# A change to a kernel

A Trainium2 kernel in raw Bass for eight cores. Each change is traced through the code before it is run; then its result is given, and at the end why.

## The inputs

From the reference program:

~~~python
kernel_name = 'mk_prb_d1_jaxref_2048_6394d0'
~~~

The reference program's inputs, by name, type and shape, before any split over the cores:

~~~text
L0_attn_x: float32 [8, 2048, 2048]
L0_attn_Wq: float32 [2048, 2048]
L0_attn_Wk: float32 [2048, 2048]
L0_attn_Wv: float32 [2048, 2048]
L0_attn_Wo: float32 [2048, 2048]
L0_ffn_ln1_w: float32 [2048]
L0_ffn_ln2_w: float32 [2048]
L0_ffn_Wq: float32 [2048, 2048]
L0_ffn_Wk: float32 [2048, 2048]
L0_ffn_Wv: float32 [2048, 2048]
L0_ffn_Wo: float32 [2048, 2048]
L0_ffn_A: float32 [2048, 16]
L0_ffn_B: float32 [16, 8192]
L0_ffn_W_in_base: float32 [8192, 2048]
L0_ffn_W_up_base: float32 [8192, 2048]
L0_ffn_W_down: float32 [2048, 8192]
~~~

## The kernel

This version passes the check below. Parts that the changes do not touch are left out, as marked.

~~~python
import numpy as np
import ml_dtypes
from contextlib import ExitStack
import concourse.bass as bass
import concourse.mybir as mybir
from concourse.bass_utils import run_bass_kernel_spmd
F32 = mybir.dt.float32
BF16 = mybir.dt.bfloat16
U8 = mybir.dt.uint8
AF = mybir.ActivationFunctionType
ALU = mybir.AluOpType
AX = mybir.AxisListType
D = 2048
NT = 2048
H = 16
HD = 128
FF = 8192
NJ = D // 128
NTB = NT // 512
NFC = FF // 128
RSQ_HD = float(1.0 / np.sqrt(HD))
KB = 1024
ONES_PAIR = float(np.array([0x3F803F80], np.uint32).view(np.float32)[0])
def _tile_lhsT(wT, bm=128, bk=128):
    K, M = wT.shape
    return np.ascontiguousarray(
        wT.reshape(K // bk, bk, M // bm, bm).transpose(2, 1, 0, 3).reshape(M // bm, bk, (K // bk) * bm))
def host_prep(inputs):
    f = np.float32
    g = {}
    def t_of(key):
        return np.ascontiguousarray(np.asarray(inputs[key], f).T)
    for nm, key in [("wq1t", "L0_attn_Wq"), ("wk1t", "L0_attn_Wk"), ("wo1t", "L0_attn_Wo"),
                    ("wq2t", "L0_ffn_Wq"), ("wk2t", "L0_ffn_Wk"),
                    ("wint", "L0_ffn_W_in_base"), ("wupt", "L0_ffn_W_up_base"),
                    ("wdnt", "L0_ffn_W_down")]:
        g[nm] = _tile_lhsT(t_of(key))
    g["wv1t"] = _tile_lhsT(t_of("L0_attn_Wv"), bm=256)
    g["wo2t"] = _tile_lhsT(np.asarray(inputs["L0_ffn_Wo"], f))
    g["wv2t"] = np.ascontiguousarray(np.asarray(inputs["L0_ffn_Wv"], f).reshape(H, 128, D))
    A = np.asarray(inputs["L0_ffn_A"], f)
    g["a_t"] = np.ascontiguousarray(A.reshape(NJ, 128, 16).transpose(1, 0, 2).reshape(128, NJ * 16))
    b4 = np.zeros((4, 32, FF), f)
    b4[:, 0:16, :] = np.asarray(inputs["L0_ffn_B"], f)
    g["b_t"] = b4.reshape(128, FF)
    g["ln1t"] = np.ascontiguousarray(np.asarray(inputs["L0_ffn_ln1_w"], f).reshape(NJ, 128).T)
    g["ln2t"] = np.ascontiguousarray(np.asarray(inputs["L0_ffn_ln2_w"], f).reshape(NJ, 128).T)
    half = HD // 2
    theta = 10000.0 ** (-np.arange(half, dtype=np.float64) * 2.0 / HD)
    ang = np.arange(NT, dtype=np.float64)[None, :] * theta[:, None]
    g["ropec"] = np.ascontiguousarray(np.concatenate([np.cos(ang), np.cos(ang)], axis=0).astype(f))
    g["ropes"] = np.ascontiguousarray(np.concatenate([np.sin(ang), -np.sin(ang)], axis=0).astype(f))
    i = np.arange(128)
    g["trim"] = (i[:, None] <= i[None, :]).astype(f).astype(ml_dtypes.bfloat16)
    g["ident"] = np.eye(128, dtype=f).astype(ml_dtypes.bfloat16)
    x = np.asarray(inputs["L0_attn_x"], f)
    xs = [(np.ascontiguousarray(x[c]), np.ascontiguousarray(x[c].T)) for c in range(x.shape[0])]
    return g, xs
class Once:
    def __init__(self, e):
        self.e = e
        self.seen = {}
    def wait_ge(self, sem, value):
        if self.seen.get(sem.name, 0) < value:
            self.e.wait_ge(sem, value)
            self.seen[sem.name] = value
def col0(qb, t):
    return max(0, t - 4 * qb) * 128
class Plan:
    def __init__(self):
        self.tiles = [(h, qb, t) for h in range(H) for qb in range(NTB) for t in range(4 * qb + 4)]
        self.nt = len(self.tiles)
        self.bank, self.prev, self.user = {}, {}, {}
        self.pj, self.rope, self.vev, self.fold, self.xt = {}, {}, {}, {}, {}
        self.ev2, self.nm = {}, {}
        self.ring, self.at = [5, 6, 7], 0
        self.weights = self.weight_order()
        self.slot, self.wval, self.loads = {}, {}, {}
        self.next_load = 0
        self.first_attention()
        self.second_attention()
    def last_tile(self, h):
        return 40 * h + 39
    def weight_order(self):
        o = [("q1", 0), ("k1", 0), ("v1", 0, 0), ("v1", 0, 1)]
        for h in range(H):
            if h + 1 < H:
                o += [("q1", h + 1), ("k1", h + 1)]
                if (h + 1) % 2 == 0:
                    o += [("v1", (h + 1) // 2, 0), ("v1", (h + 1) // 2, 1)]
            for g in ([h - 1] if h else []) + ([h] if h == H - 1 else []):
                o += [("wo2", g), ("wv2", g)]
        o += [("wo1", ic) for ic in range(16)]
        for h in range(H):
            o += [("q2", h), ("k2", h)]
        return o
    def load(self, slot, after=None):
        if self.next_load < len(self.weights):
            name = self.weights[self.next_load]
            self.next_load += 1
            self.slot[name] = slot
            self.wval[name] = 16 * (1 + sum(1 for n in self.loads.values() if n == slot))
            self.loads[name] = slot
            if after is not None:
                self.frees.setdefault(after, []).append(name)
    def take(self, key, bank=None):
        if bank is None:
            bank = self.ring[self.at % len(self.ring)]
            self.at += 1
        self.bank[key] = bank
        self.prev[key] = self.user.get(bank)
        self.user[bank] = key
    def group(self, key):
        self.take(key)
        self.pj[key] = len(self.pj) + 1
        kind = key[0]
        for kinds, table in ((("q", "k"), self.rope), (("v",), self.vev), (("woa", "wva"), self.fold),
                             (("wo1",), self.xt), (("q2", "k2"), self.ev2)):
            if kind in kinds:
                table[key] = len(table) + 1
    def first_attention(self):
        self.frees = {}
        for s in range(4):
            self.load(s)
        for what, key in LN_ORDER:
            if what == "turn":
                for u in range(2):
                    self.take(("turn", key, u), 2 * (key % 2) + u)
            elif what == "first":
                self.group(key)
        for w, key in ((("q1", 0), ("q", 0, 3)), (("k1", 0), ("k", 0, 3)),
                       (("v1", 0, 0), ("v", 0, 7)), (("v1", 0, 1), ("v", 0, 7))):
            self.load(self.slot[w], key)
        self.steps1 = [([], [], []) for _ in range(self.nt + LAG)]
        queue = []
        def pump(budget, out):
            while budget > 0 and queue:
                key, j, cost = queue.pop(0)
                if j == 0:
                    self.group(key)
                out.append((key, j))
                if j == self.length(key) - 1:
                    self.release_first(key)
                budget -= cost
        for i, (pre, mid, post) in enumerate(self.steps1):
            if i < self.nt:
                h, qb, t = self.tiles[i]
                if t == 0 and qb == 0:
                    pump(1e9, pre)
                    if h + 1 < H:
                        queue += self.fill_first(h + 1)
                        rate = (272 if (h + 1) % 2 == 0 else 142) / 40
                    else:
                        rate = 106 / 40
                    for g in ([h - 1] if h else []) + ([h] if h == H - 1 else []):
                        queue += [(("woa", g), j, 0.4) for j in range(NJ)]
                        queue += [(("wva", g), j, 0.4) for j in range(NJ)]
                if i == self.rows_step:
                    for ic in range(3):
                        queue += [(("wo1", ic, 0), j, 1.0) for j in range(H)]
                self.take(("qk", i), i % 2)
            pump(rate * 0.5, mid)
            if i >= LAG:
                h, qb, t = self.tiles[i - LAG]
                if t == 0:
                    self.take(("sv", h, qb), 2 + (h * 4 + qb) % 2)
                    self.take(("dn", h, qb), 4)
            pump(rate * 0.5, post)
        pump(1e9, self.steps1[-1][2])
        self.ring, self.at = list(range(8)), 0
        for ic in range(16):
            for tb in range(1 if ic < 3 else 0, NTB):
                self.group(("wo1", ic, tb))
            self.load(self.slot["wo1", ic], ("wo1", ic, 3))
        for pr in range(8):
            self.take(("vp", pr))
        self.load(4, ("vp", 7))
        self.load(5, ("vp", 7))
    rows_step = 40 * (H - 1) + 4 + 3
    def fill_first(self, h):
        out = [((w, h, tb), j, 1.0) for w in "qk" for tb in range(NTB) for j in range(NJ)]
        if h % 2 == 0:
            out += [(("v", h, pr), j, 0.5) for pr in range(8) for j in range(2 * NJ)]
        return out
    def length(self, key):
        return 2 * NJ if key[0] == "v" else NJ
    def weight_of(self, key):
        return {"q": "q1", "k": "k1", "woa": "wo2", "wva": "wv2"}.get(key[0], key[0]), key[1]
    def release_first(self, key):
        kind = key[0]
        if kind in ("q", "k") and key[2] == 3 or kind in ("woa", "wva"):
            self.load(self.slot[self.weight_of(key)], key)
        if kind == "v" and key[2] == 7:
            for s in range(2):
                self.load(self.slot["v1", key[1] // 2, s], key)
    def second_attention(self):
        self.before2 = []
        self.steps2 = [([], [], []) for _ in range(self.nt + LAG)]
        self.rest2 = [[] for _ in range(self.nt + LAG)]
        queue = self.fill_second(0)
        def pump(budget, out):
            while budget > 0 and queue:
                key, j, cost = queue.pop(0)
                if j == 0 and key[0] in ("q2", "k2"):
                    self.group(key)
                if key[0] == "nm":
                    self.take(key)
                    self.nm[key] = len(self.nm) + 1
                out.append((key, j))
                if key[0] in ("q2", "k2") and key[2] == 3 and j == NJ - 1:
                    self.load(self.slot[key[0], key[1]], key)
                budget -= cost
        pump(1e9, self.before2)
        self.ring = [5, 6, 7]
        loads = adds = 0
        early = [(kind, jc) for jc in range(8) for kind in ("b11", "b22", "hc")]
        late = [(kind, jc) for jc in range(8) for kind in ("he", "b12")]
        for i, (pre, mid, post) in enumerate(self.steps2):
            if i < self.nt:
                h, qb, t = self.tiles[i]
                if t == 0 and qb == 0:
                    pump(1e9, pre)
                    if h + 1 < H:
                        queue += self.fill_second(h + 1)
                if i % 5 == 0 and h < 9:
                    if loads < 64:
                        self.rest2[i].append(("load", loads))
                        loads += 1
                    if loads - adds == 2 or loads == 64 and adds < 64 and self.rest2[i] == []:
                        self.rest2[i].append(("add", adds))
                        adds += 1
                if h == 8 and qb == 1 and t == 0:
                    self.rest2[i].append(("rows", 0))
                if h >= 9 and i % 8 == 0 and early:
                    self.rest2[i].append(("piece", early.pop(0)))
                if h == H - 1 and i % 2 == 1 and late:
                    self.rest2[i].append(("piece", late.pop(0)))
                if i == self.nt - 16:
                    self.rest2[i].append(("sums", 0))
                self.take(("qk2", i), QKB2[i % 3])
            pump(138 / 40 * 0.5, mid)
            if i >= LAG:
                h, qb, t = self.tiles[i - LAG]
                if t == 0:
                    self.take(("sv2", h, qb), 2 + (h * 4 + qb) % 2)
            pump(138 / 40 * 0.5, post)
        pump(1e9, self.steps2[-1][2])
        assert not early and not late and adds == 64 and not queue
    def fill_second(self, h):
        out, pend = [], []
        for w in ("q2", "k2"):
            for tb in range(NTB):
                for j in range(NJ):
                    out.append(((w, h, tb), j, 1.0))
                    if j == 8 and len(pend) > 1:
                        out.append((("nm", h, pend.pop(0)), 0, 1.0))
                pend.append((0 if w == "q2" else 4) + tb)
        out += [(("nm", h, c), 0, 1.0) for c in pend]
        return out + [(("nend", h), 0, 0.0)]
def ffn_jobs():
    for hf in range(2):
        for ch in range(2):
            for p in range(16):
                yield "gate", hf, ch, p
                yield "up", hf, ch, p
            for ic in range(16):
                yield "down", hf, ch, ic
JOBS = list(ffn_jobs())
PAIR_JOBS = [n for n, job in enumerate(JOBS) if job[0] != "down"]
PAIR_NO = {n: k for k, n in enumerate(PAIR_JOBS)}
DOWN_NO = {n: k for k, n in enumerate(n for n, job in enumerate(JOBS) if job[0] == "down")}
NR = 3
def layernorm_order():
    for t in range(NT // 128):
        yield "norm", t
        if t:
            yield from turned(t - 1)
    yield from turned(NT // 128 - 1)
def turned(t):
    yield "turn", t
    if t % 2 == 0 and t:
        yield "first", ("v", 0, t // 2 - 1)
    if t % 4 == 0 and t:
        yield "first", ("q", 0, t // 4 - 1)
    if t % 4 == 1 and t > 1:
        yield "first", ("k", 0, t // 4 - 1)
    if t == NT // 128 - 1:
        yield from [("first", ("v", 0, 7)), ("first", ("q", 0, 3)), ("first", ("k", 0, 3))]
LN_ORDER = list(layernorm_order())
LAG = 3
QKB2 = (0, 1, 4)
SEMS = (
    "tri idn ln1 ln2 rc rs at const x0 x1 x2 x3 x4 x5 w0 w1 w2 w3 w4 w5 "
    "bn bnv std nrm turn rows rowa r0 r1 r2 xn xo0 xo1 xo2 xo3 "
    "pj rope vev fold qk sq pwa pwd msk sv arm rec p0 p1 p2 arep xt xd0 xd1 xd2 xd3 h1 "
    "vpm vpz vp vpe pj2 ev2 qsq nm nr nfd nfa qk2 ex msk2 sv2 rec2 mod rx0 rx1 rb0 rb1 res "
    "rh0 rh1 xi0 xi1 xp0 xp1 xp2 xp3 xp4 xp5 xp6 xp7 h2 m2z bb0 bb1 th ths thl lin m2 "
    "fw0 fw1 fw2 fs fp sn fv sg gu dn ob ob0 ob1 ob2 ob3 ob4 ob5"
).split()
def build():
    nc = bass.Bass("TRN2", target_bir_lowering=False)
    din = {}
    def dram_in(name, shape, dt=F32):
        din[name] = nc.dram_tensor(name, list(shape), dt, kind="ExternalInput").ap()
        return din[name]
    xN = dram_in("xnat", [NT, D])
    xT = dram_in("xt", [D, NT])
    for n, shape in [
        ("wq1t", [16, 128, 2048]), ("wk1t", [16, 128, 2048]), ("wv1t", [8, 128, 4096]),
        ("wo1t", [16, 128, 2048]), ("wq2t", [16, 128, 2048]), ("wk2t", [16, 128, 2048]),
        ("wo2t", [16, 128, 2048]), ("wv2t", [16, 128, 2048]),
        ("wint", [NFC, 128, 2048]), ("wupt", [NFC, 128, 2048]), ("wdnt", [16, 128, 8192]),
        ("a_t", [128, 256]), ("b_t", [128, FF]), ("ln1t", [128, NJ]), ("ln2t", [128, NJ]),
        ("ropec", [128, NT]), ("ropes", [128, NT]),
    ]:
        dram_in(n, shape)
    dram_in("trim", [128, 128], BF16)
    dram_in("ident", [128, 128], BF16)
    outT = nc.dram_tensor("outt", [D, NT], F32, kind="ExternalOutput").ap()
    xn_sp = nc.dram_tensor("xn_sp", [NJ, 128, NT], BF16, kind="Internal").ap()
    rows_sp = nc.dram_tensor("rows_sp", [3, NT], F32, kind="Internal").ap()
    base_sp = nc.dram_tensor("base_sp", [NJ, NTB, 128, 512], F32, kind="Internal").ap()
    th_sp = nc.dram_tensor("th_sp", [16, 1024], F32, kind="Internal").ap()
    def weight_src(name):
        k = name[0]
        if k == "v1":
            return din["wv1t"][name[1]][:, name[2] * 2048:(name[2] + 1) * 2048]
        return din[{"q1": "wq1t", "k1": "wk1t", "wo1": "wo1t", "q2": "wq2t", "k2": "wk2t",
                    "wo2": "wo2t", "wv2": "wv2t"}[k]][name[1]]
    plan = Plan()
    tiles, NTL = plan.tiles, plan.nt
    with ExitStack() as ctx:
        NW = 6
        O_XN, O_AO, O_W = 0, 64 * KB, 128 * KB
        O_C = O_W + NW * 4 * KB
        O_A = O_C + 2 * KB
        O_B = O_A + 32 * KB
        TOTAL = O_B + 21 * KB
        start = (nc.sbuf_base + 31) // 32 * 32
        ctx.enter_context(nc.sbuf_tensor("arena", [128, TOTAL], U8))
        def at(name, cols, dt, off, rows=128):
            return nc.alloc_sbuf_tensor_at(name, [rows, cols], dt, offset=start + off)
        XNALL = at("xn", NJ * 2048, BF16, O_XN)
        XN = [XNALL[:, j * 2048:(j + 1) * 2048] for j in range(NJ)]
        AO = [at(f"ao{j}", 2048, BF16, O_AO + j * 4 * KB) for j in range(H)]
        W = [at(f"w{j}", 2048, BF16, O_W + j * 4 * KB) for j in range(NW)]
        c = O_C
        TRI = at("tri", 128, BF16, c)
        ONES = at("ones", 128, BF16, c + 256)
        AT = at("at", 368, BF16, c + 512)
        LN1 = at("ln1s", NJ, F32, c + 1248)
        LN2 = at("ln2s", NJ, F32, c + 1312)
        WOA = at("woa", 256, BF16, c + 1376)
        NMX = at("nmax", 8, F32, c + 1888)
        NEGB = at("negb", H, F32, c + 1920)
        ROPEC = at("ropec_s", 2048, F32, O_A)
        ROPES = at("ropes_s", 2048, F32, O_A + 8 * KB)
        T1 = [at(f"tr{i}", 512, F32, O_A + (16 + 2 * i) * KB) for i in range(2)]
        V = [at(f"v{i}", 2048, BF16, O_A + (20 + 4 * i) * KB) for i in range(3)]
        K1 = [at(f"k{i}", 2048, BF16, O_B + 4 * i * KB) for i in range(2)]
        S4 = [at(f"sa{i}", 512, BF16, O_B + (8 + i) * KB) for i in range(5)]
        Z = [at(f"z{i}", 512, F32, O_B + (13 + 2 * i) * KB) for i in range(3)]
        ARM = at("arm", 512, F32, O_B + 19 * KB)
        XF = [at(f"xf{i}", 2048, F32, O_AO + 8 * i * KB) for i in range(6)]
        XM = [at(f"xm{i}", 2048, BF16, O_AO + (48 + 4 * i) * KB) for i in range(3)]
        c = O_AO + 60 * KB
        IDENT = at("ident_s", 128, BF16, c)
        BNS = [at(f"bns{i}", 24, F32, c + 256 + 96 * i) for i in range(2)]
        MV = at("mv", 32, F32, c + 448)
        VE = at("ve", 16, F32, c + 576)
        NM = at("nm", 16, F32, c + 640)
        RS = at("rs16", 16, F32, c + 704)
        NB = at("nb16", 16, F32, c + 768)
        MR = at("mr16", 16, F32, c + 832)
        RSH16 = at("rsh16", 16, F32, c + 896)
        Q0 = at("q0", 2048, BF16, O_W + 5 * 4 * KB)
        RSHREP = at("rshrep", 2048, F32, O_A)
        MREP = at("mrep", 2048, F32, O_A + 8 * KB)
        WVA = at("wva", 4096, BF16, O_W + 16 * KB)
        AREP = at("arep", 2048, F32, O_A + 24 * KB)
        XT = [at(f"xt{i}", 512, F32, O_B + 2 * i * KB) for i in range(4)]
        RX = [at(f"rx{i}", 512, F32, O_A + (16 + 2 * i) * KB) for i in range(2)]
        RB = [at(f"rb{i}", 512, F32, O_A + (20 + 2 * i) * KB) for i in range(2)]
        VP = at("vp", 16 * 1024 + 128, BF16, O_AO)
        Q2 = [at(f"qq{i}", 2048, BF16, O_AO + (36 + 4 * i) * KB) for i in range(2)]
        K2 = [at(f"kk{i}", 2048, BF16, O_AO + (44 + 4 * i) * KB) for i in range(2)]
        MOD = at("modn", 2048, F32, O_AO + 56 * KB)
        PT = [at(f"pt{i}", 512, BF16, O_B + i * KB) for i in range(5)]
        QSQ = [at(f"qs{i}", 512, BF16, O_B + (5 + i) * KB) for i in range(2)]
        ARM2 = at("armb", 512, F32, O_B + 7 * KB)
        TMP = at("tmpn", 512, F32, O_B + 16 * KB)
        HB, HD, HE = [at(f"h{n}", 4096, BF16, O_XN + 8 * i * KB) for i, n in enumerate("bde")]
        SUM = [[at(f"s{n}{i}", 1024, BF16, O_XN + (24 + 6 * i + 2 * j) * KB) for j, n in enumerate("abc")]
               for i in range(2)]
        GU = [at(f"gu{i}", 1024, BF16, O_XN + (36 + 2 * i) * KB) for i in range(32)]
        XNP = [at(f"xnp{i}", 512, BF16, O_XN + (56 + i) * KB) for i in range(8)]
        SG = {n: at(f"sg{n}", 512, F32, O_AO + (36 + 2 * i) * KB) for i, n in enumerate(("11", "12", "21", "22"))}
        OB = [at(f"ob{i}", 512, F32, O_AO + (44 + 2 * i) * KB) for i in range(6)]
        R = [at(f"r{i}", 4096, BF16, O_W + 8 * i * KB) for i in range(NR)]
        B11, B22, HA, HC = [at(f"h{n}", 4096, BF16, O_A + 8 * i * KB) for i, n in enumerate(("11", "22", "a", "c"))]
        SN = [{n: at(f"sn{n}{i}", 512, F32, O_B + (6 * i + 2 * j) * KB) for j, n in enumerate("431")}
              for i in range(2)]
        RSH = [[at(f"rh{hf}{i}", 512, F32, O_B + (10 - 2 * hf + 2 * i) * KB) for i in range(2)] for hf in range(2)]
        XNA = [at(f"xna{i}", 512, BF16, O_B + (14 + i) * KB) for i in range(2)]
        XNQ = [at(f"xnq{i}", 512, BF16, O_B + i * KB) for i in range(8)]
        MT = [at("mta", 512, F32, O_B + 16 * KB), at("mtb", 512, F32, O_B + 12 * KB)]
        THL = at("thl", 512, F32, O_B + 14 * KB)
        BB = [at(f"bb{i}", 512, BF16, O_B + (18 + i) * KB) for i in range(2)]
        M2 = at("m2", 512, BF16, O_B + 20 * KB)
        ps = [ctx.enter_context(nc.psum_tensor(f"ps{i}", [128, 512], F32)) for i in range(8)]
        S = {n: ctx.enter_context(nc.semaphore(f"s_{n}")) for n in SEMS}
        block = ctx.enter_context(nc.Block())
        vpv = VP[:, 0:16384].rearrange("p (t h c) -> p t h c", t=16, h=H)
        vp32 = VP[:].bitcast(F32)
        def qtile(h):
            return Q0 if h == 0 else AO[h]
        def vslice(k, h):
            o = (k * H + h) * 64
            return VP[:, o:o + 128]
        def blk(tb):
            return slice(tb * 512, (tb + 1) * 512)
        def arm_no(h, qb):
            return 2 * (4 * h + qb)
        def mod_no(h, qb):
            n = 4 * h + qb
            return n + 1 if h == 0 else 4 + 2 * (n - 4) + 2
        NTT = NT // 128
        def x_done(t):
            return 16 * (t // 6 + 1)
        xnv = XNALL[:].rearrange("p (j t) -> p j t", j=NJ)
        def res_store(ic, tb):
            n = 4 * ic + tb
            return S[f"rb{n % 2}"], 16 * (2 * (n // 2) + 2)
        base_at, count_n = {}, [0, 0, 0, 0]
        n_early = n_late = 0
        for key in plan.xt:
            if key[1] < 3 and key[2] == 0:
                n = n_early % 2
                n_early += 1
            else:
                n = (2 + n_late) % 4
                n_late += 1
            count_n[n] += 16
            base_at[key] = (n, count_n[n])
        def mask_no(i):
            h, qb, t = tiles[i]
            return 16 * h + 4 * qb + t - 4 * qb + 1
        ALL2 = plan.ev2["k2", H - 1, 3]
        LIN = [(6, 7), (4, 5)]
        H2_OPS = (80, 152)
        def banks(job):
            return dict(zip(("11", "21", "12", "22"), range(4) if job[0] == "gate" else range(4, 8)))
        def raw_done(n):
            return 32 * (n // NR + 1)
        def cols(tile, j):
            return tile[:, j * 512:(j + 1) * 512]
        @block.tensor
        def _(e):
            pe = Once(e)
            def bank_free(key):
                old = plan.prev[key]
                if old is None:
                    return
                k = old[0]
                if k == "turn":
                    pe.wait_ge(S["xn"], 2 * old[1] + old[2] + 1)
                elif k in ("q", "k"):
                    pe.wait_ge(S["rope"], 3 * plan.rope[old])
                elif k == "v":
                    pe.wait_ge(S["vev"], 2 * plan.vev[old])
                elif k in ("woa", "wva"):
                    pe.wait_ge(S["fold"], plan.fold[old])
                elif k == "wo1":
                    pe.wait_ge(S["xt"], plan.xt[old])
                elif k == "qk":
                    pe.wait_ge(S["sq"], old[1] + 1)
                elif k == "dn":
                    pe.wait_ge(S["arm"], arm_no(old[1], old[2]) + 1)
                elif k == "sv":
                    pe.wait_ge(S["arm"], arm_no(old[1], old[2]) + 2)
                elif k == "vp":
                    pe.wait_ge(S["vpe"], 2 * old[1] + 2)
                elif k in ("q2", "k2"):
                    pe.wait_ge(S["ev2"], plan.ev2[old])
                elif k == "nm":
                    pe.wait_ge(S["nr"], plan.nm[old])
                elif k == "qk2":
                    pe.wait_ge(S["ex"], old[1] + 1)
                elif k == "sv2":
                    pe.wait_ge(S["mod"], mod_no(old[1], old[2]))
            def weight(name):
                pe.wait_ge(S[f"w{plan.slot[name]}"], plan.wval[name])
                return W[plan.slot[name]]
# ... lines 494 to 540 left out
            def poly_qk(i):
                h, qb, t = tiles[i]
                o = col0(qb, t)
                pe.wait_ge(S["rope"], 3 * max(plan.rope["k", h, t // 4], plan.rope["q", h, qb]))
                bank_free(("qk", i))
                e.matmul(ps[i % 2][:, o:512], K1[h % 2][:, t * 128:(t + 1) * 128],
                         qtile(h)[:, qb * 512 + o:(qb + 1) * 512], start=True, stop=True).then_inc(S["qk"], 1)
            def poly_sv(i):
                h, qb, t = tiles[i]
                o = col0(qb, t)
                sv, first, last = plan.bank["sv", h, qb], t == 0, t == 4 * qb + 3
                s4 = S4[i % 5]
                if t >= 4 * qb:
# ... lines 554 to 558 left out
                pe.wait_ge(S["vev"], 2 * plan.vev["v", h // 2 * 2, 7])
                if first:
                    bank_free(("sv", h, qb))
                e.matmul(ps[sv][:, o:512], V[h % 3][:, t * 128:(t + 1) * 128], s4[:, o:512], start=first, stop=last)
                if first:
                    bank_free(("dn", h, qb))
                e.matmul(ps[4][:, o:512], ONES[:], s4[:, o:512], start=first, stop=last).then_inc(S["sv"], 1)
            for what, key in LN_ORDER:
                if what == "turn":
                    turn(key)
                elif what == "first":
                    for j in range(plan.length(key)):
                        proj(key, j)
            for i, (pre, mid, post) in enumerate(plan.steps1):
                for key, j in pre:
                    proj(key, j)
                if i < NTL:
                    poly_qk(i)
                for key, j in mid:
                    proj(key, j)
                if i >= LAG:
                    poly_sv(i - LAG)
                for key, j in post:
                    proj(key, j)
            for ic in range(16):
                for tb in range(1 if ic < 3 else 0, NTB):
                    for j in range(H):
                        proj(("wo1", ic, tb), j)
# ... lines 587 to 597 left out
            def proj2(key, j):
                if key[0] == "nend":
                    return
                b = plan.bank[key]
                if j == 0:
                    bank_free(key)
                if key[0] == "nm":
                    n = plan.nm[key]
                    pe.wait_ge(S["qsq"], n)
                    e.matmul(ps[b][:], ONES[:], QSQ[(n - 1) % 2][:], start=True, stop=True).then_inc(S["nm"], 1)
                    return
                w = weight((key[0], key[1]))
# ... lines 610 to 614 left out
            def soft_qk(i):
                h, qb, t = tiles[i]
                o = col0(qb, t)
                b = QKB2[i % 3]
                pe.wait_ge(S["ev2"], max(plan.ev2["k2", h, t // 4], plan.ev2["q2", h, qb]))
                bank_free(("qk2", i))
                e.matmul(ps[b][:, o:512], K2[h % 2][:, t * 128:(t + 1) * 128],
                         Q2[h % 2][:, qb * 512 + o:(qb + 1) * 512], start=True, stop=True).then_inc(S["qk2"], 1)
            def soft_sv(i):
                h, qb, t = tiles[i]
                o = col0(qb, t)
                sv, first, last = plan.bank["sv2", h, qb], t == 0, t == 4 * qb + 3
                if t >= 4 * qb:
                    pe.wait_ge(S["msk2"], mask_no(i))
                else:
                    pe.wait_ge(S["ex"], i + 1)
                pe.wait_ge(S["vpe"], 16)
                if first:
                    bank_free(("sv2", h, qb))
                e.matmul(ps[sv][:, o:512], vslice(t, h), PT[i % 5][:, o:512], start=first,
                         stop=last).then_inc(S["sv2"], 1)
            for key, j in plan.before2:
                proj2(key, j)
            for i, (pre, mid, post) in enumerate(plan.steps2):
                for key, j in pre:
                    proj2(key, j)
                if i < NTL:
                    soft_qk(i)
                for key, j in mid:
                    proj2(key, j)
                if i >= LAG:
                    soft_sv(i - LAG)
                for key, j in post:
                    proj2(key, j)
            def lin(hf):
                for i in range(2):
# ... lines 651 to 663 left out
                    m.then_inc(S["lin"], 1)
            def product(bank, lhs, rhs, first):
                for j in range(8):
                    m = e.matmul(ps[bank][:], lhs[:, j * 128:(j + 1) * 128], cols(rhs, j),
                                 start=first and j == 0, stop=j == 7, skip_group_check=not first)
                return m
            def pair(n, job):
# ... lines 671 to 740 left out
        def _(e):
# ... lines 742 to 755 left out
            def turned_copy(t):
                for u in range(2):
                    act.wait_ge(S["turn"], 2 * t + u + 1)
                    p = ps[plan.bank["turn", t, u]][:].bitcast(BF16)
                    e.activation(out=xnv[:, 8 * u:8 * u + 8, t * 128:(t + 1) * 128],
                                 in_=p.rearrange("p (j t) -> p j t", j=8), func=AF.Copy).then_inc(S["xn"], 1)
            def second_std():
                act.wait_ge(S["rows"], 4)
                e.activation(out=RSH16[:], in_=RSH16[:], func=AF.Ln).then_inc(S["rowa"], 1)
                act.wait_ge(S["rowa"], 1)
                e.activation(out=RSH16[:], in_=RSH16[:], func=AF.Exp, scale=-0.5).then_inc(S["rowa"], 1)
# ... lines 767 to 776 left out
            def ends(units):
                for key, j in units:
                    if key[0] == "v" and j == 2 * NJ - 1:
                        v_copy(key)
            def poly_sq(i):
                h, qb, t = tiles[i]
                o = col0(qb, t)
                if i >= 3 and (i - 3) % 2 == 0:
                    act.wait_ge(S["pwa"], (i - 3) // 2 + 1)
                elif i >= 3:
                    act.wait_ge(S["pwd"], (i - 3) // 2 + 1)
                act.wait_ge(S["qk"], i + 1)
                e.activation(out=Z[i % 3][:, o:512], in_=ps[i % 2][:, o:512], func=AF.Square).then_inc(S["sq"], 1)
            def poly_pow(i):
                h, qb, t = tiles[i]
                o = col0(qb, t)
                act.wait_ge(S["sq"], i + 1)
                act.wait_ge(S["sv"], i - 4)
                e.activation(out=S4[i % 5][:, o:512], in_=Z[i % 3][:, o:512], func=AF.Square).then_inc(S["pwa"], 1)
            def poly_rec(h, qb):
                n = arm_no(h, qb)
                act.wait_ge(S["arm"], n + 1)
                e.activation(out=ARM[:], in_=ARM[:], func=AF.Ln).then_inc(S["rec"], 1)
                act.wait_ge(S["rec"], n + 1)
                e.activation(out=ARM[:], in_=ARM[:], func=AF.Exp, scale=-1.0).then_inc(S["rec"], 1)
# ... lines 802 to 808 left out
            second_std()
            for i, (pre, mid, post) in enumerate(plan.steps1):
                ends(pre)
                if i < NTL:
                    poly_sq(i)
                if 1 <= i <= NTL and (i - 1) % 2 == 0:
                    poly_pow(i - 1)
                ends(mid)
                if i >= LAG:
                    h, qb, t = tiles[i - LAG]
                    if t == 4 * qb + 3:
                        poly_rec(h, qb)
                ends(post)
            act.wait_ge(S["vpm"], 1)
            act.wait_ge(S["vpz"], 2)
# ... lines 824 to 829 left out
            def norm_end(h):
                act.wait_ge(S["nfd"], 4 * h + 3)
                e.activation(out=NMX[:, 0:1], in_=NMX[:, 0:1], func=AF.Ln).then_inc(S["nfa"], 1)
                act.wait_ge(S["nfa"], 2 * h + 1)
                e.activation(out=NMX[:, 0:1], in_=NMX[:, 0:1], func=AF.Exp, scale=0.5).then_inc(S["nfa"], 1)
            def ends2(units):
                for key, j in units:
                    if key[0] == "nend":
                        norm_end(key[1])
            def soft_exp(i):
# ... lines 840 to 849 left out
            def soft_rec(h, qb, i):
# ... lines 851 to 859 left out
                e.activation(out=ARM2[0:16, :], in_=ARM2[0:16, :], func=AF.Exp, scale=-1.0).then_inc(S["rec2"], 1)
            ends2(plan.before2)
            for i, (pre, mid, post) in enumerate(plan.steps2):
                ends2(pre)
                if i < NTL:
                    soft_exp(i)
                ends2(mid)
                if i >= LAG:
                    h, qb, t = tiles[i - LAG]
                    if t == 4 * qb + 3:
                        soft_rec(h, qb, i - LAG)
                ends2(post)
            act.wait_ge(S["mod"], mod_no(H - 1, 3))
            e.activation(out=MOD[0:16, :], in_=MOD[0:16, :], func=AF.Tanh).then_inc(S["th"], 1)
            def snap(k, which, bank):
                act.wait_ge(S["fp"], 7 * k + "431".index(which) + 1)
                e.activation(out=SN[k % 2][which][:], in_=ps[bank][:], func=AF.Copy).then_inc(S["sn"], 1)
            def silu(dst, src):
                e.activation(out=dst, in_=src, func=AF.Silu).then_inc(S["sg"], 1)
# ... lines 879 to 904 left out
        def _(e):
# ... lines 906 to 918 left out
            def rows():
                dve.wait_ge(S["std"], 3 * NTT)
                e.tensor_scalar_mul(out=MR[:], in0=NB[:], scalar1=-1.0).then_inc(S["rows"], 1)
                e.tensor_tensor(out=RSH16[:], in0=MV[:].rearrange("p (t c) -> p t c", c=2)[:, :, 1], in1=RS[:],
                                op=ALU.mult).then_inc(S["rows"], 1)
                dve.wait_ge(S["rows"], 2)
                e.tensor_tensor(out=RSH16[:], in0=RSH16[:], in1=RS[:], op=ALU.mult).then_inc(S["rows"], 1)
                dve.wait_ge(S["rows"], 3)
                e.tensor_scalar_add(out=RSH16[:], in0=RSH16[:], scalar1=1e-6).then_inc(S["rows"], 1)
# ... lines 928 to 947 left out
            def fold(key):
                h, p = key[1], ps[plan.bank[key]]
                dve.wait_ge(S["pj"], plan.pj[key])
                if key[0] == "woa":
                    e.tensor_copy(out=WOA[:, h * 16:(h + 1) * 16], in_=p[:, 0:16]).then_inc(S["fold"], 1)
                else:
                    dve.wait_ge(S["qk"], plan.last_tile(0) + 1)
                    e.tensor_copy(out=WVA[:].rearrange("p (j c) -> p j c", j=NJ)[:, :, h * 16:(h + 1) * 16],
                                  in_=p[:, 0:256].rearrange("p (j c) -> p j c", j=NJ)).then_inc(S["fold"], 1)
            def wo1_out(key):
                ic, tb = key[1], key[2]
                n, done = base_at[key]
                dve.wait_ge(S["pj"], plan.pj[key])
                dve.wait_ge(S["p1"], 16)
                dve.wait_ge(S["qk"], plan.last_tile(14) + 1 if n < 2 else NTL)
                dve.wait_ge(S[f"xd{n}"], done - 16)
                e.tensor_tensor(out=XT[n][:], in0=ps[plan.bank[key]][:], in1=MREP[:, blk(tb)],
                                op=ALU.subtract).then_inc(S["xt"], 1)
            def ends(units):
                for key, j in units:
                    if j == plan.length(key) - 1:
                        if key[0] in ("q", "k"):
                            rope(key)
                        elif key[0] in ("woa", "wva"):
                            fold(key)
                        elif key[0] == "wo1":
                            wo1_out(key)
            def poly_pow(i):
                h, qb, t = tiles[i]
                o = col0(qb, t)
                dve.wait_ge(S["sq"], i + 1)
                dve.wait_ge(S["sv"], i - 4)
                e.tensor_tensor(out=S4[i % 5][:, o:512], in0=Z[i % 3][:, o:512], in1=Z[i % 3][:, o:512],
                                op=ALU.mult).then_inc(S["pwd"], 1)
            def poly_out(h, qb, i):
                n = arm_no(h, qb)
                dve.wait_ge(S["sv"], i + 1)
                dve.wait_ge(S["arm"], n)
                e.tensor_scalar_max(out=ARM[:], in0=ps[4][:], scalar1=1e-6).then_inc(S["arm"], 1)
                dve.wait_ge(S["rec"], n + 2)
                e.tensor_tensor(out=AO[h][:, blk(qb)], in0=ps[plan.bank["sv", h, qb]][:], in1=ARM[:],
                                op=ALU.mult).then_inc(S["arm"], 1)
            stats(0)
            for what, key in LN_ORDER:
                if what == "norm" and key + 1 < NTT:
                    stats(key + 1)
                elif what == "first" and key[0] != "v":
                    rope(key)
            rows()
            for i, (pre, mid, post) in enumerate(plan.steps1):
                ends(pre)
                if i == plan.rows_step:
                    dve.wait_ge(S["p2"], 16)
                    e.tensor_scalar_add(out=AREP[:], in0=AREP[:], scalar1=1.0).then_inc(S["arep"], 1)
                if 1 <= i <= NTL and (i - 1) % 2 == 1:
                    poly_pow(i - 1)
                ends(mid)
                if i >= LAG:
                    h, qb, t = tiles[i - LAG]
                    if t == 4 * qb + 3:
                        poly_out(h, qb, i - LAG)
                ends(post)
            for ic in range(16):
                for tb in range(1 if ic < 3 else 0, NTB):
                    wo1_out(("wo1", ic, tb))
                dve.wait_ge(S["p0"], 16)
# ... lines 1014 to 1021 left out
            def q2_out(key):
                which, h, tb = key
                dst = Q2 if which == "q2" else K2
                dve.wait_ge(S["pj2"], plan.ev2[key])
                if h >= 2:
                    dve.wait_ge(S["qk2"], plan.last_tile(h - 2) + 1)
                dve.wait_ge(S["pj"], plan.pj["wo1", 15, 3])
                e.tensor_copy(out=dst[h % 2][:, blk(tb)], in_=ps[plan.bank[key]][:]).then_inc(S["ev2"], 1)
            def norm_max(key):
                h, col = key[1], key[2]
                dve.wait_ge(S["nm"], plan.nm[key])
                dve.wait_ge(S["nfd"], 4 * h)
                e.reduce_max(out=NMX[:, col:col + 1], in_=ps[plan.bank[key]][:], axis=AX.X).then_inc(S["nr"], 1)
# ... lines 1035 to 1044 left out
            def ends2(units):
                for key, j in units:
                    if key[0] in ("q2", "k2") and j == NJ - 1:
                        q2_out(key)
                    elif key[0] == "nm":
                        norm_max(key)
                    elif key[0] == "nend":
                        norm_end(key[1])
            def soft_out(h, qb):
# ... lines 1054 to 1067 left out
            def residual(n):
                r, k, tb = n % 2, n // 2, n % 4
                dve.wait_ge(S[f"rx{r}"], 16 * (k + 1))
                dve.wait_ge(S["arep"], 1)
                e.tensor_tensor(out=RX[r][:], in0=RX[r][:], in1=AREP[:, blk(tb)], op=ALU.mult).then_inc(S["res"], 1)
                dve.wait_ge(S[f"rb{r}"], 16 * (2 * k + 1))
                dve.wait_ge(S["res"], 2 * n + 1)
                e.tensor_tensor(out=RB[r][:], in0=RB[r][:], in1=RX[r][:], op=ALU.add).then_inc(S["res"], 1)
            h2_n = {}
            def scaled(dst, src, jc, hf, i):
                e.scalar_tensor_tensor(out=dst, in0=src, scalar=LN2[:, jc:jc + 1], in1=RSH[hf][i][:], op0=ALU.mult,
                                       op1=ALU.mult).then_inc(S["h2"], 1)
                h2_n["n"] = h2_n.get("n", 0) + 1
            def mixed(dst, a, b, op):
                dve.wait_ge(S["h2"], h2_n["n"])
                e.tensor_tensor(out=dst, in0=a, in1=b, op=op).then_inc(S["h2"], 1)
                h2_n["n"] += 1
# ... lines 1085 to 1104 left out
            def sums(n):
# ... lines 1106 to 1114 left out
                e.tensor_tensor(out=a21, in0=a21, in1=a11, op=ALU.subtract).then_inc(S["fs"], 1)
            ends2(plan.before2)
            n_early = n_late = 0
            for i, (pre, mid, post) in enumerate(plan.steps2):
                ends2(pre)
                for what, n in plan.rest2[i]:
                    if what == "add":
# ... lines 1122 to 1130 left out
                    elif what == "piece":
                        dve.wait_ge(S["pj2"], ALL2)
                        piece(*n, 0, XNP[n_late % 8], S[f"xp{n_late % 8}"], 16 * (n_late // 8 + 1))
                        n_late += 1
                ends2(mid)
                if i >= LAG:
                    h, qb, t = tiles[i - LAG]
                    if t == 4 * qb + 3:
                        soft_out(h, qb)
                ends2(post)
            def lora(hf):
                for i in range(2):
# ... lines 1143 to 1204 left out
            for n, job in enumerate(JOBS):
                if job[0] == "gate" and job[2:] == (0, 0):
                    lora(job[1])
                if n + 1 < len(JOBS) and JOBS[n + 1][0] != "down":
                    sums(n + 1)
                if job[0] != "down":
# ... lines 1211 to 1225 left out
        def _(e):
            gp = Once(e)
            def wload(name):
                slot = plan.slot[name]
                gp.wait_ge(S[f"w{slot}"], plan.wval[name] - 16)
                e.dma_start(out=W[slot][:], in_=weight_src(name)).then_inc(S[f"w{slot}"], 16)
# ... lines 1232 to 1236 left out
            def freed(key):
                for name in plan.frees.get(key, []):
                    gp.wait_ge(S["pj"], plan.pj[key])
                    wload(name)
            def ends(units):
                for key, j in units:
                    if j == plan.length(key) - 1:
                        freed(key)
# ... lines 1245 to 1255 left out
            for key in (("v", 0, 7), ("q", 0, 3), ("k", 0, 3)):
                freed(key)
            for i, (pre, mid, post) in enumerate(plan.steps1):
                ends(pre)
                if 1 <= i <= NTL:
                    h, qb, t = tiles[i - 1]
                    if t >= 4 * qb:
                        poly_mask(i - 1)
                ends(mid)
                ends(post)
            for ic in range(16):
                freed(("wo1", ic, 3))
# ... lines 1268 to 1274 left out
            def square(key):
                which, h, tb = key
                src = (Q2 if which == "q2" else K2)[h % 2][:, blk(tb)]
                n = plan.ev2[key]
                for k in range(4):
                    gp.wait_ge(S[f"xd{k}"], count_n[k])
                gp.wait_ge(S["ev2"], n)
                gp.wait_ge(S["nm"], n - 2)
                e.tensor_tensor(out=QSQ[(n - 1) % 2][:], in0=src, in1=src, op=ALU.mult).then_inc(S["qsq"], 1)
            def ends2(units):
                for key, j in units:
                    if key[0] in ("q2", "k2") and j == NJ - 1:
                        square(key)
                        for name in plan.frees.get(key, []):
                            gp.wait_ge(S["pj2"], plan.ev2[key])
                            wload(name)
            def soft_mask(i):
                h, qb, t = tiles[i]
                o = col0(qb, t)
                pt = PT[i % 5]
                gp.wait_ge(S["ex"], i + 1)
                e.tensor_tensor(out=pt[:, o:o + 128], in0=pt[:, o:o + 128], in1=TRI[:],
                                op=ALU.mult).then_inc(S["msk2"], 1)
            def load_first():
                gp.wait_ge(S["pj2"], ALL2)
                for n in range(NR):
                    for u in range(2):
                        src = din["wint" if JOBS[n][0] == "gate" else "wupt"][2 * JOBS[n][3] + u]
                        e.dma_start(out=R[n][:, u * 2048:(u + 1) * 2048], in_=src).then_inc(S[f"fw{n}"], 16)
            ends2(plan.before2)
            for i, (pre, mid, post) in enumerate(plan.steps2):
                ends2(pre)
                if i == plan.last_tile(H - 2) + 1:
                    load_first()
                if i < NTL:
                    h, qb, t = tiles[i]
                    if t >= 4 * qb:
                        soft_mask(i)
                ends2(mid)
                ends2(post)
            def load_b(g):
                if g >= 2:
                    gp.wait_ge(S["fp"], 7 * (4 * (g - 2) + 3))
                gp.wait_ge(S[f"bb{g % 2}"], 16 * (g // 2))
                hg = g % 16
                e.dma_start(out=BB[g % 2][:], in_=din["b_t"][:, hg * 512:(hg + 1) * 512]).then_inc(S[f"bb{g % 2}"], 16)
# ... lines 1321 to 1340 left out
            for n, job in enumerate(JOBS):
                if n + NR < len(JOBS):
                    load_job(n + NR)
                if job[0] == "gate" and job[3] % 2 == 1:
# ... lines 1345 to 1348 left out
        def _(e):
            sp = Once(e)
            def load_x(t):
                if t >= 6:
                    sp.wait_ge(S["nrm"], t - 5)
                    sp.wait_ge(S[f"x{t % 6}"], x_done(t - 6))
                e.dma_start(out=XF[t % 6][:], in_=xN[t * 128:(t + 1) * 128, :]).then_inc(S[f"x{t % 6}"], 16)
# ... lines 1356 to 1376 left out
            def xn_out(tb):
                sp.wait_ge(S["xn"], 8 * (tb + 1))
                for jc in range(NJ):
                    r = jc % 4
                    sp.wait_ge(S[f"xo{r}"], 16 * (4 * tb + jc // 4))
                    e.dma_start(out=xn_sp[jc][:, blk(tb)], in_=XN[jc][:, blk(tb)]).then_inc(S[f"xo{r}"], 16)
            for tb in range(NTB):
                xn_out(tb)
            rows_out()
            def load_rows():
                sp.wait_ge(S["rope"], 3 * plan.rope["k", H - 1, 3])
                for r in range(3):
                    sp.wait_ge(S[f"r{r}"], 16)
                e.dma_start(out=RSHREP[:], in_=rows_sp[2].partition_broadcast(128)).then_inc(S["p0"], 16)
                e.dma_start(out=MREP[:], in_=rows_sp[1].partition_broadcast(128)).then_inc(S["p1"], 16)
                sp.wait_ge(S["sv"], plan.last_tile(14) + 1)
                e.dma_start(out=AREP[:], in_=rows_sp[0].partition_broadcast(128)).then_inc(S["p2"], 16)
            def base_out(key):
                n, done = base_at[key]
                sp.wait_ge(S["xt"], plan.xt[key])
                sp.wait_ge(S[f"xd{n}"], done - 16)
                e.dma_start(out=base_sp[key[1], key[2]], in_=XT[n][:]).then_inc(S[f"xd{n}"], 16)
            for i, (pre, mid, post) in enumerate(plan.steps1):
                if i == plan.rows_step:
                    load_rows()
                for key, j in pre + mid + post:
                    if key[0] == "wo1" and j == H - 1:
                        base_out(key)
            for ic in range(16):
                for tb in range(1 if ic < 3 else 0, NTB):
                    base_out(("wo1", ic, tb))
            def residual_load(n):
                ic, tb, r, k = n // 4, n % 4, n % 2, n // 2
                sp.wait_ge(S[f"rb{r}"], 16 * 2 * k)
                sp.wait_ge(S["sv"], NTL)
                sp.wait_ge(S[f"rx{r}"], 16 * k)
                e.dma_start(out=RX[r][:], in_=xT[ic * 128:(ic + 1) * 128, blk(tb)]).then_inc(S[f"rx{r}"], 16)
                q, done = base_at["wo1", ic, tb]
                sp.wait_ge(S[f"xd{q}"], done)
                e.dma_start(out=RB[r][:], in_=base_sp[ic, tb]).then_inc(S[f"rb{r}"], 16)
            def residual_store(n):
                r = n % 2
                sp.wait_ge(S["res"], 2 * n + 2)
                sp.wait_ge(S[f"rb{r}"], 16 * (2 * (n // 2) + 1))
                e.dma_start(out=base_sp[n // 4, n % 4], in_=RB[r][:]).then_inc(S[f"rb{r}"], 16)
# ... lines 1422 to 1432 left out
            def load_piece(kind, j, hf, dst, sem, before):
                jc = j if kind in ("b11", "b12") else 8 + j
                tb = 2 * hf + (kind in ("b22", "b12"))
                sp.wait_ge(sem, before)
                e.dma_start(out=dst[:], in_=xn_sp[jc][:, blk(tb)]).then_inc(sem, 16)
            def h2_count(pieces):
                return sum({"b11": 1, "b22": 2, "b12": 3, "hce": 3}.get(kind, 2) for kind, j in pieces)
            done = []
            n_early = n_late = 0
            for i in range(NTL):
                for what, n in plan.rest2[i]:
# ... lines 1444 to 1449 left out
                    elif what == "piece" and n[0] in ("b11", "b22", "hc"):
# ... lines 1451 to 1455 left out
                        load_piece(*n, 0, XNA[r], S[f"xi{r}"], 16 * (n_early // 2))
                        done.append(n)
                        n_early += 1
                    elif what == "piece":
# ... lines 1460 to 1463 left out
                        load_piece(*n, 0, XNP[r], S[f"xp{r}"], 16 * (n_late // 8))
                        done.append(n)
                        n_late += 1
            sp.wait_ge(S["th"], 1)
# ... lines 1468 to 1479 left out
            def store_block(m):
                part, ic, i = m // 32, m % 32 // 2, m % 2
                tb = 2 * (part // 2) + i
                sp.wait_ge(S["ob"], m + 1)
                sp.wait_ge(S[f"ob{m % 6}"], 16 * (2 * (m // 6) + 1))
                dst = outT[ic * 128:(ic + 1) * 128, blk(tb)] if part % 2 else base_sp[ic, tb]
                e.dma_start(out=dst, in_=OB[m % 6][:]).then_inc(S[f"ob{m % 6}"], 16)
# ... lines 1487 to 1511 left out
            for r in range(6):
                sp.wait_ge(S[f"ob{r}"], 16 * 2 * len(range(r, 128, 6)))
    return nc
def kernel(**inputs):
    g, xs = host_prep(inputs)
    nc = build()
    in_maps = []
    for c in range(8):
        m = dict(g)
        m["xnat"], m["xt"] = xs[c]
        in_maps.append(m)
    res = run_bass_kernel_spmd(nc, in_maps, core_ids=list(range(8)))
    outs = [np.ascontiguousarray(np.asarray(r["outt"], np.float32).T) for r in res.results]
    return np.stack(outs)
~~~

## The check

Each version is built for the chip and then run in the instruction-level simulator with its race detector on. The run must end, and the outputs must be finite and agree with the reference within bounds. A version can fail by a data race, a semaphore race, a deadlock, NaN or inf, wrong values, a read of memory that it has not written, or a refusal by the build. The simulator fills memory that was never written with NaN and refuses most reads of bytes that still belong to an earlier tile.

## Change 1, to the kernel above

~~~diff
--- before.py
+++ after.py
@@ -197,10 +197,13 @@
         self.before2 = []
         self.steps2 = [([], [], []) for _ in range(self.nt + LAG)]
         self.rest2 = [[] for _ in range(self.nt + LAG)]
-        queue = self.fill_second(0)
+        queue = self.fill_second()
+        ended = [-1]
         def pump(budget, out):
             while budget > 0 and queue:
                 key, j, cost = queue.pop(0)
+                if key[0] == "nend":
+                    ended[0] = key[1]
                 if j == 0 and key[0] in ("q2", "k2"):
                     self.group(key)
                 if key[0] == "nm":
@@ -210,7 +213,9 @@
                 if key[0] in ("q2", "k2") and key[2] == 3 and j == NJ - 1:
                     self.load(self.slot[key[0], key[1]], key)
                 budget -= cost
-        pump(1e9, self.before2)
+        while ended[0] < 0:
+            pump(1, self.before2)
+        pump(LEAD2, self.before2)
         self.ring = [5, 6, 7]
         loads = adds = 0
         early = [(kind, jc) for jc in range(8) for kind in ("b11", "b22", "hc")]
@@ -218,10 +223,8 @@
         for i, (pre, mid, post) in enumerate(self.steps2):
             if i < self.nt:
                 h, qb, t = self.tiles[i]
-                if t == 0 and qb == 0:
-                    pump(1e9, pre)
-                    if h + 1 < H:
-                        queue += self.fill_second(h + 1)
+                while ended[0] < h:
+                    pump(1, pre)
                 if i % 5 == 0 and h < 9:
                     if loads < 64:
                         self.rest2[i].append(("load", loads))
@@ -238,25 +241,28 @@
                 if i == self.nt - 16:
                     self.rest2[i].append(("sums", 0))
                 self.take(("qk2", i), QKB2[i % 3])
-            pump(138 / 40 * 0.5, mid)
+            pump(136 / 40 * 0.5, mid)
             if i >= LAG:
                 h, qb, t = self.tiles[i - LAG]
                 if t == 0:
                     self.take(("sv2", h, qb), 2 + (h * 4 + qb) % 2)
-            pump(138 / 40 * 0.5, post)
+            pump(136 / 40 * 0.5, post)
         pump(1e9, self.steps2[-1][2])
         assert not early and not late and adds == 64 and not queue
-    def fill_second(self, h):
+    def fill_second(self):
         out, pend = [], []
-        for w in ("q2", "k2"):
-            for tb in range(NTB):
-                for j in range(NJ):
-                    out.append(((w, h, tb), j, 1.0))
-                    if j == 8 and len(pend) > 1:
-                        out.append((("nm", h, pend.pop(0)), 0, 1.0))
-                pend.append((0 if w == "q2" else 4) + tb)
-        out += [(("nm", h, c), 0, 1.0) for c in pend]
-        return out + [(("nend", h), 0, 0.0)]
+        for h in range(H):
+            for w in ("q2", "k2"):
+                for tb in range(NTB):
+                    for j in range(NJ):
+                        out.append(((w, h, tb), j, 1.0))
+                        first = w == "q2" and tb == 0
+                        if first and j in (4, 12) and pend or not first and j == 8 and len(pend) > 1:
+                            out.append((pend.pop(0), 0, 1.0))
+                            if first and j == 12:
+                                out.append((("nend", h - 1), 0, 0.0))
+                    pend.append(("nm", h, (0 if w == "q2" else 4) + tb))
+        return out + [(key, 0, 1.0) for key in pend] + [(("nend", H - 1), 0, 0.0)]
 def ffn_jobs():
     for hf in range(2):
         for ch in range(2):
@@ -289,6 +295,7 @@
 LN_ORDER = list(layernorm_order())
 LAG = 3
 QKB2 = (0, 1, 4)
+LEAD2 = 10
 SEMS = (
     "tri idn ln1 ln2 rc rs at const x0 x1 x2 x3 x4 x5 w0 w1 w2 w3 w4 w5 "
     "bn bnv std nrm turn rows rowa r0 r1 r2 xn xo0 xo1 xo2 xo3 "
~~~

### Trace

1. The diff, hunk by hunk.
 - `queue = self.fill_second()`: one list for all 16 heads replaces one list per head. `ended` records the last `nend` popped.
 - `while ended[0] < 0: pump(1, self.before2)` then `pump(LEAD2, self.before2)`: the prologue stops partway into head 1. It touches PSUM banks of `list(range(8))`.
 - `while ended[0] < h: pump(1, pre)` replaces the drain at each head start, and `queue += self.fill_second(h + 1)` goes.
 - `138 / 40` becomes `136 / 40` in both pumps.
 - `fill_second` moves the last two `nm` of a head, and its `nend`, into the next head's first group, at j = 4 and j = 12.
 - `LEAD2 = 10` is new. No SBUF buffer or semaphore is added.

2. Is the pairing of QSQ slots and counts kept? `square` uses n = `plan.ev2[key]` and `proj2` uses n = `plan.nm[key]`. `pend` is first in, first out across heads, so the nm order stays the group order. Numbering groups g1, g2 and so on, g3 carries nm1, g8 carries nm6, g9 carries nm7 at j 4 and nm8 at j 12. The wait `gp.wait_ge(S["nm"], n - 2)` for square 9 needs nm7, which PE issues at g9 j 4, before g9 ends. Square 10 needs nm8, issued at g9 j 12. These counts agree.

3. Is NMX reused too soon? `norm_max` waits `S["nfd"], 4 * h`. The first nm of head 1, nm9, is popped in g11, after `("nend", 0)` following g9 j 12. The DVE list keeps that order. The body of DVE `norm_end` is partly left out; on the printed order this closes.

4. Does a group left open at the end of `before2` collide with a tile's bank? The ring restarts at 0 before the late `wo1` groups: 16 * 4 - 3 = 61 takes, then 8 `vp` takes, so `at` = 69. Head 0 takes 8 groups and 6 nm: 69 to 82. g9 takes 83 (bank 3), nm7 84 (bank 4), nm8 85 (bank 5), g10 86 (86 % 8 = bank 6). The loop ends on a `pump(1)` that pops the free `nend` and then j 13. `pump(10)` then takes j 14, j 15 and g10 j 0 to 7. So g10 stays open in bank 6. Step 0 takes `QKB2[0]` = 0, and `sv2` uses 2 and 3. Bank 6 is not among them, so this suspicion closes with that arithmetic.

5. The ring becomes `[5, 6, 7]` with `at` = 87. g11 gets 87 % 3 = 0, bank 5; nm9 gets 88, bank 6, whose previous user is g10, and `bank_free` waits `S["ev2"]` for it. g10 is complete by then, and head 1 has no qk2 condition in `q2_out`. Closed.

6. How fast does the queue now run? Each `pump(1.7, ...)` starts a fresh budget: 1.7, 0.7, -0.3, so two unit-cost items per pump and four per step. The old 1.725 also gave four, but the old queue held only one head's items and ran dry at the head's end. The new queue does not stop there. A head has 128 matmuls and 8 nm, 136 items, while 40 steps take up to 160. Head h + 2 can therefore start while head h is still in its tiles.

7. What must a head 2 projection wait for? `q2_out` has `if h >= 2: dve.wait_ge(S["qk2"], plan.last_tile(h - 2) + 1)`. For h = 2 this is qk2 >= 40, because `dst[h % 2]` is the buffer head 0 still reads. So no data race arises on Q2; the question is whether PE can reach qk2 = 40 first.

8. Position of the queue by hand. By the end of `before2`, head 1 has had g9's 18 items (16 matmuls, nm7, nm8) and 8 of g10: 26 of the 136 items from g9 up to g17. 110 remain. Steps 0 to 26 take 108; the mid of step 27 takes 2. The post of step 27 starts g17 = ("q2", 2, 0) with j 0 and 1. Items 3 to 6 go in step 28, 7 to 10 in step 29, 11 to 14 in step 30. The mid of step 31 takes nm16, the free `nend` and j 13; its post takes j 14 and 15. g18 = ("q2", 2, 1) begins in the mid of step 32.

9. Which bank does g18 take? From `at` = 87: g11 87, nm9 88, g12 89, nm10 90, and so on to g16 97, nm14 98. g17 takes 99 (bank 5), nm15 100 (bank 6), nm16 101 (bank 7), g18 102 (bank 5). So `plan.prev` of g18 is g17.

10. PE at step 32 runs `soft_qk(32)`, then g18 j 0, where `proj2` calls `bank_free(key)`. The line `pe.wait_ge(S["ev2"], plan.ev2[old])` asks for ev2 >= 17. The 17th increment comes from `q2_out(("q2", 2, 0))` on DVE, which first needs qk2 >= 40. PE has issued qk tiles 0 to 32, so qk2 can reach 33 at most, and only `soft_qk` increments it. Tiles 33 to 39 stand behind the blocked PE wait. PE waits for DVE and DVE for PE.

11. Can anything else release it? `ev2` is incremented only in the `q2_out` printed, on one in-order DVE stream, so no later one can supply the count. The part of `proj2` left out, lines 610 to 614, comes after the printed `bank_free` call for j = 0. `Once` drops a wait only if the value was already awaited, and 17 was not: earlier PE waits name ev2 of earlier groups. Other engines cannot signal qk2. An unseen line cannot remove this wait.

12. Remaining places. `while ended[0] < 1: pump(1, pre)` at i = 40 would find head 1's `nend` already popped in step 31, so NEGB ordering on the engine lists holds. Weight loads keep the order q2, k2 per head and still follow j = NJ - 1 of tb 3. The final assertion on `queue` holds, since the last pump drains it.

13. Weighing: QSQ, NMX and the open bank are covered by printed waits or counts. The cycle in step 10 depends on no timing: PE at step 32 of the second attention needs ev2 = 17, DVE needs qk2 = 40, and PE stands at 33. The forecast is a deadlock, met on every schedule that gets that far.

Verdict before the run: it deadlocks (chance of passing: 3 in 100).

### Result

The version deadlocked.

~~~text
DeadlockException: Deadlock detected!
simulate(): machine quiescent with 5 timeline(s) still parked — deadlock:
  Core 0: PE waits for DVE, DVE waits for PE.
  Core 0: PE is stuck at I-10602 (EventSemaphore, just before kernel.py:618): s_ev2 (Sem162) is 16 and must be >= 17. DVE I-38002 (TensorCopy, kernel.py:1036) would add 1, but comes 1 instruction after I-38001, where DVE is stuck; 111 more instructions would add to it.
  Core 0: DVE is stuck at I-38001 (EventSemaphore, just before kernel.py:1036): s_qk2 (Sem168) is 33 and must be >= 40. PE I-10609 (Matmult, kernel.py:628) would add 1, but comes 7 instructions after I-10602, where PE is stuck; 606 more instructions would add to it.
  Core 0: ACT is stuck at I-31888 (EventSemaphore, just before kernel.py:855): s_qk2 (Sem168) is 33 and must be >= 34. PE I-10609 (Matmult, kernel.py:628) would add 1, but comes 7 instructions after I-10602, where PE is stuck; 606 more instructions would add to it.
  Core 0: PL is stuck at I-43799 (EventSemaphore, just before kernel.py:1290): s_ev2 (Sem162) is 16 and must be >= 17. DVE I-38002 (TensorCopy, kernel.py:1036) would add 1, but comes 1 instruction after I-38001, where DVE is stuck; 111 more instructions would add to it.
  Core 0: SP is stuck at I-45938 (EventSemaphore, just before kernel.py:1428): s_res (Sem178) is 12 and must be >= 14. DVE I-38004 (TensorTensor, kernel.py:1079) would add 1, but comes 3 instructions after I-38001, where DVE is stuck; 115 more instructions would add to it.
~~~

## Trying a fix

Steps 8 to 10 found this cycle: PE at I-10602 wants `s_ev2` 17 for the group after `("q2", 2, 0)`, and DVE at I-38001 wants `s_qk2` 40 with 33 issued. ACT, PL and SP wait behind it. A repair can hold `("q2", h, 1)` until tile `last_tile(h - 2)` is issued.

~~~diff
--- before.py
+++ after.py
@@ -200,7 +200,12 @@
         queue = self.fill_second()
         ended = [-1]
+        issued = [0]
         def pump(budget, out):
             while budget > 0 and queue:
-                key, j, cost = queue.pop(0)
+                key, j, cost = queue[0]
+                if (key[0] == "q2" and key[2] == 1 and j == 0
+                        and issued[0] < self.last_tile(key[1] - 2) + 1):
+                    break
+                queue.pop(0)
                 if key[0] == "nend":
                     ended[0] = key[1]
@@ -242,4 +247,5 @@
                     self.rest2[i].append(("sums", 0))
                 self.take(("qk2", i), QKB2[i % 3])
+                issued[0] = i + 1
             pump(136 / 40 * 0.5, mid)
             if i >= LAG:
~~~

The group after `("q2", 2, 0)` now starts in the mid list of step 39, behind `soft_qk(39)`, so qk2 reaches 40 first. Each head has 136 items at four per step from there, so its `nend` comes before its tiles, and head 15 ends before `load_first` at step 600. Pool masks for tiles 36 to 39 wait behind the early `square`, but `soft_sv(36)` follows `soft_qk(39)`. Waits in left-out lines are the remaining risk. Chance of passing: 86 in 100.

The patched version passed the check.

The run confirms that the wait cycle is gone; the patched version was not run on a chip. The patch cures the order and drops no wait. It gives up filler on PE between the early end of ("q2", h, 0) and the step that issues `last_tile(h - 2)`, for head 2 steps 32 to 38, so the spread over 40 steps is not even. Another place to mend is `pump`, by carrying its overshoot, with a smaller `LEAD2`.

## Why change 1 failed

The rule that decides: no group may stand in PE's order before the qk tiles that the evacuation of its bank's previous user waits for. It comes from `dve.wait_ge(S["qk2"], plan.last_tile(h - 2) + 1)` together with `bank_free`. Before the change, `queue += self.fill_second(h + 1)` ran only at a head's start, when every tile of the head before had been issued.

The Trainium skill's page on debugging hangs names unsatisfiable waits as a hang cause; a chip would hang too (not run).

The trace in hindsight. The forecast was right. Steps 8 to 10 decided it, and the message bears out their counts. The seven instructions from I-10602 to I-10609 also fit one instruction per projection matmul: the two of mid, `soft_sv(29)`, two of post, one wait, then the next qk. Two remarks are false. Step 3 calls the body of the DVE `norm_end` partly left out, but none of it is printed. Step 13 is wrong for the same reason where it calls NMX covered by printed waits or counts: the `nfd` increments that `norm_max` waits for are not printed. Steps 3 and 12 lean on that body for NMX and NEGB; the deadlock does not settle those, though the patched version passes with the same item order there. Step 11's doubt about an unseen release is settled: 16 + 1 + 111 = 128 increments, one per group, and the last 112 stand behind DVE's wait.

To carry over. When a change lets filler work run across a boundary that used to stop it, recount the real items per step, including budget overshoot. Then check that no group is issued whose bank waits on an evacuation that itself waits for later instructions of the same engine.
